# A change to a kernel

A Trainium2 kernel in raw Bass. Each change is traced through the code before it is run; then its result is given, and at the end why.

## The inputs

From the reference program:

~~~python
kernel_name = 'mk_flamingo_gated_d2_seqx_r4_20b055'
~~~

The reference program's inputs, by name, type and shape:

~~~text
x: float32 [8, 256, 512]
ctx_2048: float32 [8, 256, 512]
mask_SxS2_bc0: bool [256, 256]
mask_BxS2_bk0: bool [8, 256]
g_xattn: float32 [2]
g_ffn: float32 [2]
L0_xattn_Wq: float32 [512, 512]
L0_xattn_bq: float32 [512]
L0_xattn_Wk: float32 [128, 512]
L0_xattn_bk: float32 [128]
L0_xattn_Wv: float32 [128, 512]
L0_xattn_bv: float32 [128]
L0_xattn_Wo: float32 [512, 512]
L0_xattn_bo: float32 [512]
L0_ffn_w_fc: float32 [2048, 512]
L0_ffn_w_proj: float32 [512, 2048]
L1_xattn_Wq: float32 [512, 512]
L1_xattn_Wg: float32 [512, 512]
L1_xattn_bg: float32 [512]
L1_xattn_Wkv: float32 [1024, 512]
L1_xattn_Wo: float32 [512, 512]
L1_ffn_w12: float32 [8, 512, 512]
L1_ffn_w3: float32 [8, 512, 256]
L1_ffn_router_w: float32 [8, 512]
L1_ffn_expert_bias: float32 [8]
L1_ffn_sw1: float32 [2048, 512]
L1_ffn_sw2: float32 [2048, 512]
L1_ffn_sw3: float32 [512, 2048]
~~~

## The kernel

This version passes the check below. Parts that the changes do not touch are left out, as marked.

~~~python
from contextlib import ExitStack
import concourse.bass as bass
from concourse import mybir
F32 = mybir.dt.float32
F16 = mybir.dt.float16
U8 = mybir.dt.uint8
I32 = mybir.dt.int32
ALU = mybir.AluOpType
ACT = mybir.ActivationFunctionType
AX_X = mybir.AxisListType.X
P = 128
B, S, D = 8, 256, 512
# ... lines 13 to 15 left out
H0, G0, HD0 = 32, 8, 16
STK = 64
H1, HD1 = 16, 32
F0 = 2048
FS, E, FR = 2048, 8, 256
TOP = 2
NT = (B * S * TOP - E) // P + E
CH = 256
# ... lines 24 to 34 left out
def flamingo(nc, a, out, phases="ABCD"):
    with ExitStack() as ctx:
        used = {}
        def sb(name, shape, dt=F32, stack=None):
            used[name] = used.get(name, 0) + 1
            name = name if used[name] == 1 else f"{name}_{used[name]}"
            return (stack or ctx).enter_context(nc.sbuf_tensor(name, shape, dt))
# ... lines 42 to 59 left out
        bank = [ctx.enter_context(nc.psum_tensor(f"bank{i}", [P, 512], F32)) for i in range(8)]
        def bank16(i):
            return bank[i][:, :].bitcast(F16)
        X = sb("X", [P, TILES, D])
        ident = sb("ident", [P, P])
        ident16 = sb("ident16", [P, P], F16)
# ... lines 66 to 105 left out
        l_ch, l_var, l_rstd, l_nm, l_half = (sem("l_" + n) for n in ("chain", "var", "rstd", "nmean", "half"))
# ... lines 107 to 142 left out
        def ln_mean(dve, kind, b):
            l = nth[(kind, b)]
            dve.wait_ge(l_rstd, l + 1)
            nc.vector.scalar_tensor_tensor(out=n_mean[:, l % 2, :], in0=n_mv[:, l % 2, :, 0], scalar=-1.0,
                                           in1=n_rstd[:, l % 2, :], op0=ALU.mult, op1=ALU.mult).then_inc(l_nm, 1)
# ... lines 148 to 155 left out
        def split(pool, kind, b, t=0):
# ... lines 157 to 161 left out
            nc.gpsimd.tensor_tensor(fcut[:, j % RJ, 1, :], fx[:, j % RJ, :], fcut[:, j % RJ, 0, :],
                                    ALU.subtract).then_inc(j_lo, 1)
# ... lines 164 to 228 left out
def phase_a(nc, a, env):
    sem, bank, bank16, X, ident, ident16, tg = (env[k] for k in (
        "sem", "bank", "bank16", "X", "ident", "ident16", "tg"))
# ... lines 232 to 235 left out
    def sb(name, shape, dt=F32):
        return env["sb"](name, shape, dt, stack=st)
    KV = G0 * HD0
# ... lines 239 to 249 left out
    NST = 3
# ... lines 251 to 271 left out
    madd = sb("a_madd", [P, 2, S], F16)
    maddT = sb("a_maddT", [P, 2, S], F16)
    pad = sb("a_pad", [P, 2, B, 2])
    qs = sb("a_qs", [P, 2, H0, STK], F16)
    qT = sb("a_qT", [P, 2, H0 // 2, S], F16)
    ks = sb("a_ks", [P, 2, G0, 3, STK], F16)
# ... lines 278 to 287 stand in the diff
    pl = sb("a_pl", [P, NP, D], F16)
    rec = sb("a_rec", [P, 2, 2, 8])
    on = sb("a_on", [P, 2, 2, D])
# ... lines 291 to 298 stand in the diff
    x_in = [sem(f"n_x{i}") for i in range(3)]
    c_in = [sem(f"n_c{i}") for i in range(2)]
    w_in, o_in, g_tr, g_hi, g_lo = (sem("g_" + n) for n in ("in", "wo_in", "tr", "hi", "lo"))
    o_hi, o_lo, o_tp = (sem("o_" + n) for n in ("hi", "lo", "turned"))
    n_ch, n_var, n_rstd, n_nm, n_nrm, n_half = (sem("n_" + n) for n in (
        "chain", "var", "rstd", "nmean", "normed", "half"))
# ... lines 305 to 307 left out
    s_in = [sem(f"t_in{i}") for i in range(NST)]
    t_use, t_mag, t_part, t_tot, t_red, t_ch = (sem("t_" + n) for n in (
        "use", "mag", "part", "tot", "red", "chain"))
    t_tp = [sem(f"t_turned{i}") for i in range(2)]
# ... lines 312 to 330 stand in the diff
    def cut_piece(b, n):
        if 4 <= b < 7 and n in CUT_AT:
# ... lines 333 to 352 stand in the diff
        r, c = (i - 16) // 4, (i - 16) % 4
        return a["L0_ffn_w_proj"][r * P:(r + 1) * P, c * D:(c + 1) * D]
# ... lines 355 to 359 left out
    with nc.Block() as block:
        @block.sync
        def _(sp):
            def load_ctx(f):
                if f == 1:
                    sp.wait_ge(c_lo, 2)
                if f >= 2:
                    sp.wait_ge(x_lo, 2 * (f - 1))
                for t in range(2):
                    sp.dma_start(fbuf[:, t, :], ctx_tiles[:, 2 * f + t, :]).then_inc(c_in[t], 16)
            def place_ctx(f):
# ... lines 371 to 381 left out
            def place_x(f):
                if f >= 2:
                    sp.wait_ge(ev["Q1"], f - 1)
                for t in range(2):
                    sp.wait_ge(x_lo, 2 * (f - 1) + t + 1)
                    cols = slice(t * P, (t + 1) * P)
                    sp.dma_start_transpose(XTh[:, :, f % 2, cols], fcut[:, t, 0, :]).then_inc(x_tp[f % 2], 16)
                    sp.dma_start_transpose(XTl[:, :, f % 2, cols], fcut[:, t, 1, :]).then_inc(x_tp[f % 2], 16)
            def load_piece(l):
# ... lines 391 to 402 stand in the diff
            sp.dma_start(X[:, 0:2, :], x_tiles[:, 0:2, :]).then_inc(x_in[0], 16)
            load_ctx(0)
# ... lines 405 to 415 left out
            place_ctx(0)
            load_ctx(1)
            sp.dma_start(raw4[:, :, :], a["L0_xattn_Wo"].rearrange("(r p) c -> p r c", p=P)).then_inc(o_in, 16)
# ... lines 419 to 455 stand in the diff
        @block.tensor
        def _(pe):
            pe.sem_inc(ev["AV"], 4)
            def wait(n, b, count=1, per=1):
                pe.wait_ge(ev[n], b * per + count)
            def project(dst, xh, xl, w_h, w_l, b, tt, n, what):
# ... lines 462 to 467 left out
                nc.tensor.matmul(dst, ones2[:, :], bias[:, bias_of[what]], start=False, stop=True).then_inc(ev[n], 1)
            def q_of(b, tt):
                if tt:
# ... lines 471 to 508 stand in the diff
                for r in range(2):
                    last = nc.tensor.matmul(bk[:, r * S:(r + 1) * S], qT[:, par, 2 * g + r, tt * P:(tt + 1) * P],
# ... lines 511 to 532 stand in the diff
                wait("L", b, n + 3, NS)
                into = bank[BAV + g // 2 % 2]
                for r in range(2):
                    for qt in range(2):
# ... lines 537 to 547 stand in the diff
                wait("ON", b, G0 // 2 + 2, G0 // 2)
                for tt in range(2):
                    for k in range(KC):
                        last = nc.tensor.transpose(bank[BM + tt][:, k * P:(k + 1) * P], on[:, b % 2, tt, k * P:(k + 1) * P],
# ... lines 552 to 586 left out
            for k in range(2):
                for t in range(2):
                    last = nc.tensor.transpose(bank16(1)[:, k * S + t * P:k * S + (t + 1) * P],
                                               madd[:, t, k * P:(k + 1) * P], ident16[:, :])
            last.then_inc(k_tr, 1)
# ... lines 592 to 646 stand in the diff
        @block.scalar
        def _(act):
            act.sem_inc(ev["E"], 2)
            def wait(n, b, count=1, per=1):
                act.wait_ge(ev[n], b * per + count)
# ... lines 652 to 680 stand in the diff
                    nc.scalar.activation(oTh[:, tt], bank[BM + tt][:, :].rearrange("p (k c) -> p k c", k=KC), ACT.Copy)\
                      .then_inc(ev[f"hO{tt}"], 1)
            def normal(f, t):
                act.wait_ge(n_nm, f + 1)
                if f:
                    act.wait_ge(c_lo, 2 * f + 2)
                dst = fbuf[:, t, :] if f else stage[:, t, :]
                nc.scalar.activation(dst, X[:, 2 * f + t, :], ACT.Identity, bias=nmean[:, t:t + 1],
                                     scale=rstd[:, t:t + 1]).then_inc(n_nrm, 1)
            def absolute(i):
                act.wait_ge(s_in[i % NST], 16 * (i // NST) + 16)
# ... lines 692 to 695 left out
            def sign(i):
# ... lines 697 to 699 left out
                else:
                    act.wait_ge(t_use, NPIECE - 1 + i)
# ... lines 702 to 704 left out
            nc.scalar.activation(bias[0:1, :], brow[:, :], ACT.Copy).then_inc(k_bhi, 1)
            normal(0, 0)
            normal(0, 1)
            for g in range(8):
                act.wait_ge(g_tr, g + 1)
                if g < 2:
                    dst, src = XTh[:, :, 0, g * P:(g + 1) * P], bank[g][:, :].rearrange("p (k c) -> p k c", k=KC)
                elif g < 6:
                    dst, src = wqh[:, g - 2, :], bank[g][:, :]
                else:
                    dst, src = wkvh[:, 2 * (g - 6):2 * (g - 6) + 2, :], bank[g][:, :].rearrange("p (k c) -> p k c", k=2)
# ... lines 716 to 732 stand in the diff
                    if summed(b, n) is not None:
# ... lines 734 to 750 stand in the diff
        def _(pool):
            pool.sem_inc(ev["L"], 2)
# ... lines 753 to 756 left out
            def deviation(f):
                pool.wait_ge(n_var, f + 1)
                nc.gpsimd.tensor_tensor(rstd[:, :], ve[:, :], mhalf[:, :], ALU.pow).then_inc(n_rstd, 1)
            def ctx_high(f, t):
# ... lines 761 to 767 left out
            def ctx_low(f, t):
                pool.wait_ge(c_hi, 2 * f + t + 1)
                nc.gpsimd.tensor_tensor(fcut[:, t, 1, :], fbuf[:, t, :], fcut[:, t, 0, :],
                                        ALU.subtract).then_inc(c_lo, 1)
            def x_high(f, t):
                pool.wait_ge(n_nrm, 2 * f + t + 1)
                pool.wait_ge(c_tp[f % 2], ct_count(f))
                pool.wait_ge(c_wr, 64 * (f + 1))
                nc.gpsimd.tensor_copy(fcut[:, t, 0, :], fbuf[:, t, :]).then_inc(x_hi, 1)
            def x_low(f, t):
                pool.wait_ge(x_hi, 2 * (f - 1) + t + 1)
                nc.gpsimd.tensor_tensor(fcut[:, t, 1, :], fbuf[:, t, :], fcut[:, t, 0, :],
                                        ALU.subtract).then_inc(x_lo, 1)
            deviation(0)
            for t in range(2):
                ctx_high(0, t)
                ctx_low(0, t)
            deviation(1)
            for t in range(2):
                ctx_high(1, t)
                ctx_low(1, t)
# ... lines 789 to 812 stand in the diff
            for n, credit in (("ON", 2), ("M", 2)):
                dve.sem_inc(ev[n], credit)
            def wait(n, b, count=1, per=1):
                dve.wait_ge(ev[n], b * per + count)
            PER = G0 // 2
            nlink = Chain(dve, n_ch)
            tlink = Chain(dve, t_ch)
            def moments(f):
# ... lines 821 to 832 left out
            def mean(f):
                dve.wait_ge(n_rstd, f + 1)
                nc.vector.scalar_tensor_tensor(out=nmean[:, :], in0=mv[:, :, 0], scalar=-1.0, in1=rstd[:, :],
                                               op0=ALU.mult, op1=ALU.mult).then_inc(n_nm, 1)
            def magnitude(i):
                l = NPIECE + i
                dve.wait_ge(s_in[l % NST], 16 * (l // NST) + 16)
                m = i // 16
                nc.vector.tensor_scalar(stage[:, l % NST, :], stage[:, l % NST, :], scale[:, 2 + m:3 + m], ROUND,
                                        ALU.mult, ALU.add).then_inc(t_mag, 1)
            def scales():
# ... lines 844 to 847 left out
                nc.vector.tensor_tensor(scale[:, 6:7], scale[:, 1:2], tg[:, 2:3], ALU.mult).then_inc(t_red, 1)
            def low_q(b, tt):
                wait(f"hq{tt}", b)
                nc.vector.scalar_tensor_tensor(out=qs[:, tt, :, 2 * HD0:3 * HD0],
# ... lines 852 to 886 stand in the diff
                o = bank[BAV + p % 2][:, 0:16 * (HD0 + 1)].rearrange("p (t h c) -> p t h c", t=2, h=8)
                link(nc.vector.reciprocal(rec[:, p % 2], o[:, :, :, HD0]))
                if b >= 2 and p == 0:
                    wait("To1", b - 2)
                nc.vector.tensor_tensor(on[:, b % 2, :, p * P:(p + 1) * P].rearrange("p t (h c) -> p t h c", h=8),
                                        o[:, :, :, 0:HD0],
                                        rec[:, p % 2].unsqueeze(3).broadcast_to([P, 2, 8, HD0]), ALU.mult)\
                  .then_inc(ev["ON"], 1)
            def low_output(b):
                for tt in range(2):
                    wait(f"hO{tt}", b)
                    nc.vector.tensor_tensor(oTl[:, tt], bank[BM + tt][:, :].rearrange("p (k c) -> p k c", k=KC),
                                            oTh[:, tt], ALU.subtract).then_inc(ev[f"lO{tt}"], 1)
            def residual(b):
                for tt in range(2):
                    wait(f"O{tt}", b)
                    nc.vector.scalar_tensor_tensor(out=X[:, 2 * b + tt, :], in0=bank[BM + tt][:, :], scalar=tg[:, 0:1],
                                                   in1=X[:, 2 * b + tt, :], op0=ALU.mult, op1=ALU.add)\
                      .then_inc(ev[f"x{tt}"], 1)
# ... lines 906 to 912 stand in the diff
            nc.vector.memset(vv[:, :, :, :, HD0:HD0 + 1], 1.0)
            moments(0)
            mean(0)
            nc.vector.memset(ones2[:, :], 1.0)
            dve.wait_ge(k_bhi, 1)
            nc.vector.tensor_tensor(blow[:, :], brow[:, :], bias[0:1, :], ALU.subtract).then_inc(k_blo, 1)
            for g in range(8):
                dve.wait_ge(g_hi, g + 1)
                if g < 2:
                    cols = slice(g * P, (g + 1) * P)
                    dst, hi, src = XTl[:, :, 0, cols], XTh[:, :, 0, cols], bank[g][:, :].rearrange("p (k c) -> p k c", k=KC)
                elif g < 6:
                    dst, hi, src = wql[:, g - 2, :], wqh[:, g - 2, :], bank[g][:, :]
                else:
                    k = slice(2 * (g - 6), 2 * (g - 6) + 2)
                    dst, hi, src = wkvl[:, k, :], wkvh[:, k, :], bank[g][:, :].rearrange("p (k c) -> p k c", k=2)
                nc.vector.tensor_tensor(dst, src, hi, ALU.subtract).then_inc(g_lo, 1)
            dve.wait_ge(k_in, 32)
            nc.vector.tensor_scalar(padf[:, :], pad8[:, :], MASKED, None, ALU.mult).then_inc(k_pad, 1)
            nc.vector.tensor_scalar(madd[:, :, :], m8[:, :, :], MASKED, None, ALU.mult).then_inc(k_m, 1)
            dve.wait_ge(k_tr, 1)
            nc.vector.tensor_scalar(pad[:, :, :, 0], bank[0][:, 0:2 * B].rearrange("p (t b) -> p t b", t=2), -1.0, None,
                                    ALU.mult)
# ... lines 936 to 989 stand in the diff
def phase_b(nc, a, env):
    sem, bank, X, ident, tg = (env[k] for k in ("sem", "bank", "X", "ident", "tg"))
# ... lines 992 to 994 left out
    def sb(name, shape, dt=F32):
        return env["sb"](name, shape, dt, stack=st)
# ... lines 997 to 1035 left out
    with nc.Block() as block:
# ... lines 1037 to 1126 left out
        def _(act):
# ... lines 1128 to 1144 left out
            def high(n):
# ... lines 1146 to 1148 left out
                for g in range(NH):
                    cols = slice(g * D, (g + 1) * D)
                    nc.scalar.activation(hcut[:, n % 2, 0, cols], h32[:, n % 2, cols], ACT.Copy).then_inc(b_hi, 1)
            def high_weight(g):
                w, k = group(g)
                act.wait_ge(w_tr, g + 1)
                nc.scalar.activation(cwh[:, w, k, :], bank[6 + g % 2][:, :], ACT.Copy).then_inc(w_hi, 1)
# ... lines 1156 to 1248 left out
        def _(dve):
# ... lines 1250 to 1278 left out
            def moments(n):
                nc.vector.memset(hold[:, :], 0.0)
                link(nc.vector.bn_aggr(mv[:, n % 2, :], stats[:, n % 2, :, :].rearrange("p h s -> p (h s)")))
                nc.vector.tensor_scalar(ve[:, n % 2:n % 2 + 1], mv[:, n % 2, 1:2], 1e-6, None, ALU.add).then_inc(b_var, 1)
            def mean(n):
                dve.wait_ge(b_rs, n + 1)
                nc.vector.scalar_tensor_tensor(out=rs[:, n % 2, 1:2], in0=mv[:, n % 2, 0:1], scalar=-1.0,
                                               in1=rs[:, n % 2, 0:1], op0=ALU.mult, op1=ALU.mult).then_inc(b_nm, 1)
# ... lines 1287 to 1351 left out
def phase_c(nc, a, env):
    sem, bank, X, ident, tg = (env[k] for k in ("sem", "bank", "X", "ident", "tg"))
# ... lines 1354 to 1357 left out
    def sb(name, shape, dt=F32):
        return env["sb"](name, shape, dt, stack=st)
    WQ, WG, WK, WV, WO = range(5)
    GPH = P // HD1
    VW, AW = P + 1, P + GPH
# ... lines 1363 to 1367 left out
    vv = sb("c_v", [P, 2, KC, VW])
# ... lines 1369 to 1382 left out
    ev = {n: sem("c_" + n) for n in names}
    def ctx_rows(n):
        return slice(n * P, (n + 1) * P)
    def load_ctx(sp, b):
        for t in range(2):
            cols = slice(t * P, (t + 1) * P)
            sp.dma_start_transpose(CTh[:, :, b % 2, cols], ctx_hi[ctx_rows(2 * b + t), :]).then_inc(c_ct[b % 2], 16)
            sp.dma_start_transpose(CTl[:, :, b % 2, cols], ctx_lo[ctx_rows(2 * b + t), :]).then_inc(c_ct[b % 2], 16)
    with nc.Block() as block:
        @block.sync
        def _(sp):
# ... lines 1394 to 1402 left out
            def place_x(b):
                if b >= 2:
                    sp.wait_ge(ev["G1"], b - 1)
                for t in range(2):
                    cols = slice(t * P, (t + 1) * P)
                    env["place"](sp, "x", b, t, XTh[:, :, b % 2, cols], XTl[:, :, b % 2, cols])
# ... lines 1409 to 1461 left out
        def _(pe):
            pe.wait_ge(c_one, 1)
            def wait(n, b):
                pe.wait_ge(ev[n], b + 1)
# ... lines 1466 to 1481 left out
            for b in range(B):
# ... lines 1483 to 1495 left out
                for c in range(KC):
                    dst = bank[0][:, c * VW:(c + 1) * VW] if c < 3 else bank[1][:, 0:VW]
# ... lines 1498 to 1517 left out
                for tt in range(2):
                    wait(f"lG{tt}", b)
                    for c in range(KC):
                        qT = qq[:, c // 2, (c % 2) * 2 * P + tt * P:(c % 2) * 2 * P + (tt + 1) * P]
                        dst = bank[2 + tt][:, c * AW:(c + 1) * AW] if c < 3 else bank[6 + tt][:, 0:AW]
# ... lines 1523 to 1526 left out
        def _(act):
# ... lines 1528 to 1531 left out
            def high_output(b):
                for tt in range(2):
                    act.wait_ge(ev[f"OG{tt}"], b + 1)
                    if b:
                        act.wait_ge(ev[f"tO{tt}"], 32 * b)
                    nc.scalar.activation(ogc[:, tt, 0, :], og[:, tt, :], ACT.Copy).then_inc(ev["hO"], 1)
# ... lines 1538 to 1558 left out
            def wait(n, b):
                dve.wait_ge(ev[n], b + 1)
# ... lines 1561 to 1632 left out
def phase_d(nc, a, env):
    sem, bank, X, ident, tg, three = (env[k] for k in ("sem", "bank", "X", "ident", "tg", "three"))
    XTh, XTl, whs, wls, whd, wld, rows = (env[k] for k in ("XTh", "XTl", "whs", "wls", "whd", "wld", "rows"))
    st = ExitStack()
    def sb(name, shape, dt=F32, stack=None):
        return env["sb"](name, shape, dt, stack=stack or st)
    HC = FR // P
    JC = CH // P
    NS = FS // CH
# ... lines 1642 to 1644 left out
    LAST = NS - 1
# ... lines 1646 to 1683 left out
    before = sb("r_before", [P, TILES, E], F32, rst)
# ... lines 1685 to 1779 left out
        for tt in range(TPB):
# ... lines 1781 to 1802 left out
        for tt in range(TPB):
# ... lines 1804 to 2221 left out
~~~

## The check

Each version is built for the chip and then run in the instruction-level simulator with its race detector on. The run must end, and the outputs must be finite and agree with the reference within bounds. A version can fail by a data race, a semaphore race, a deadlock, NaN or inf, wrong values, a read of memory that it has not written, or a refusal by the build. The simulator fills memory that was never written with NaN and refuses most reads of bytes that still belong to an earlier tile.

## Change 1, to the kernel above

~~~diff
--- before.py
+++ after.py
@@ -278,10 +278,10 @@
     kn, kp = ks[:, :, :, 0, :], ks[:, :, :, 1, :]
     kT = sb("a_kT", [P, 2, 2 * G0, S], F16)
     VW = 2 * HD0 + 1
-    vv = sb("a_v", [P, 2, 2, G0, VW], F16)
-    mx = sb("a_mx", [P, 2, 2, H0 // 2])
-    nmx = sb("a_nmx", [P, 2, H0], F16)
-    nT = sb("a_nT", [H0, 2, P], F16)
+    vv = sb("a_v", [P, 3, 2, G0, VW], F16)
+    mx = sb("a_mx", [P, 2, 2, 2, H0 // 4])
+    nmx = sb("a_nmx", [P, 2, 2, H0 // 2], F16)
+    nT = sb("a_nT", [H0 // 2, 2, 2 * P], F16)
     NP = 4
     prob = sb("a_prob", [P, 2, D])
     ph = sb("a_ph", [P, NP, D], F16)
@@ -291,8 +291,8 @@
     oTh = sb("a_oTh", [P, 2, KC, P], F16)
     oTl = sb("a_oTl", [P, 2, KC, P], F16)
     names = ("Q0", "Q1", "KV0", "KV1", "hq0", "hq1", "lq0", "lq1", "hk0", "hk1",
-             "lk0", "lk1", "hv0", "hv1", "lv0", "lv1", "tq", "tk", "cq", "ck", "S", "M", "nm0", "nm1",
-             "nt", "nc", "ng", "ST", "E", "L", "AV", "ON", "To0", "To1", "hO0", "hO1", "lO0", "lO1", "O0", "O1", "x0", "x1", "ch")
+             "lk0", "lk1", "hv0", "hv1", "lv0", "lv1", "tq", "tk", "cq", "ck", "S", "M", "nm",
+             "nt", "nc", "ng0", "ng1", "ST", "E", "L", "AV", "ON", "To0", "To1", "hO0", "hO1", "lO0", "lO1", "O0", "O1", "x0", "x1", "ch")
     ev = {n: sem("a_" + n) for n in names}
     k_in, k_ch, k_pad, k_tr, k_m = (sem("k_" + n) for n in ("in", "chain", "pad", "tr", "mask"))
     k_bin, k_bhi, k_blo, k_bias = (sem("k_" + n) for n in ("bias_in", "bias_hi", "bias_lo", "bias"))
@@ -312,19 +312,19 @@
     NS = 2 * G0 * 2
     LAG = 3
     BST, BAV, BS, BM = 0, 2, 4, 6
-    PQ, PK = (0, 3), (1, 4)
-    TQ, TK = (6, 8), (7, 9)
-    FIRST, LAST = 10, 29
+    PQ, PK = (10, 14), (12, 16)
+    TURN0, TURN1 = 19, 0
+    NEG0, NEG1 = 18, 4
+    OTURN, OUT = 5, (7, 8)
     NORM = LAG + 8
-    OTURN, OUT = 11, (13, 14)
     NPIECE = 32
     ROUND = 12582912.0
-    SUM_AT = [15, 17, 19, 21, 23, 25, 27, 29]
-    CUT_AT = [15, 18, 20, 22, 26, 29]
+    SUM_AT = [1, 5, 9, 13, 17, 21, 25, 29]
+    CUT_AT = [1, 6, 11, 17, 23, 28]
     LAST_AT = [1, 3, 5, 7, 9, 11, 13, 15, 17, 19, 21, 23, 25, 27]
     def which(m):
         u = m % 16
-        return m // 16, 2 * (u // 4) + u % 2, u // 2 % 2
+        return u // 8, 4 * (m // 16) + 2 * (u // 4 % 2) + u % 2, u // 2 % 2
     def summed(b, n):
         if b < 4 and n in SUM_AT:
             return 8 * b + SUM_AT.index(n)
@@ -333,20 +333,13 @@
             return 6 * (b - 4) + CUT_AT.index(n)
         if b == 7 and n in LAST_AT:
             return 18 + LAST_AT.index(n)
-    def due(n):
-        if not FIRST <= n < LAST:
-            return range(0)
-        return range((n - FIRST) * NS // (LAST - FIRST), (n + 1 - FIRST) * NS // (LAST - FIRST))
-    NEGS = tuple(next(n for n in range(NS) if due(n).stop >= m) + 2 for m in (NS // 2, NS))
-    assert NEGS[1] < NS
-    NEGU = [max(u for u, n in enumerate(at) if n <= NEGS[0]) for at in (CUT_AT, SUM_AT)]
     def xt_count(f):
         return 64 * (f // 2 + f % 2)
     def ct_count(f):
         return 64 * (f // 2 + 1)
     def bodies(body):
         for b in range(B):
-            body(b, b % 2, b < B - 1)
+            body(b, b % 2, b < B - 1, b < B - 2)
     def wpiece(i):
         if i < 16:
             return a["L0_ffn_w_fc"][i * P:(i + 1) * P, :]
@@ -391,12 +384,12 @@
                 if l >= NST:
                     sp.wait_ge(t_use, l - NST + 1)
                 sp.dma_start(stage[:, l % NST, :], wpiece(l % NPIECE)).then_inc(s_in[l % NST], 16)
-            def place_maxima(b, tt):
-                sp.wait_ge(ev["nc"], 2 * b + tt + 1)
+            def place_maxima(b, h):
+                sp.wait_ge(ev["nc"], 2 * b + h + 1)
                 for half in range(2):
                     r = 4 * HD0 * half + NEG
-                    sp.dma_start(qT[r:r + 1, b % 2, :, tt * P:(tt + 1) * P],
-                                 nT[half * (H0 // 2):(half + 1) * (H0 // 2), tt, :]).then_inc(ev["ng"], 16)
+                    sp.dma_start(qT[r:r + 1, b % 2, 8 * h:8 * h + 8, :], nT[8 * half:8 * half + 8, h, :])\
+                      .then_inc(ev[f"ng{h}"], 16)
             def place_piece(i):
                 sp.wait_ge(t_use, NPIECE + i + 1)
                 sp.dma_start_transpose(whome(i), tern[:, i % 2, :]).then_inc(t_tp[i % 2], 16)
@@ -419,37 +412,40 @@
             place_ctx(1)
             sp.dma_start(X[:, 4:16, :], x_tiles[:, 4:16, :]).then_inc(x_in[2], 16)
             place_x(1)
+            load_ctx(2)
             for r in range(KC):
                 sp.wait_ge(o_lo, r + 1)
                 sp.dma_start_transpose(woh[:, :, r * P:(r + 1) * P], cut4[:, r, 0, :]).then_inc(o_tp, 16)
                 sp.dma_start_transpose(wol[:, :, r * P:(r + 1) * P], cut4[:, r, 1, :]).then_inc(o_tp, 16)
+            place_ctx(2)
             sp.wait_ge(g_tr, 2)
             for l in range(NST):
                 load_piece(l)
             sp.wait_ge(o_tp, 16 * 2 * KC)
             place_maxima(0, 0)
+            place_x(2)
             place_maxima(0, 1)
             for b in range(B):
-                f = b + 2
+                f = b + 3
                 if f < B:
                     load_ctx(f)
-                if b < 4:
-                    mine = [(None, 8 * b + j + NST) for j in range(8)]
-                else:
-                    mine = [(i, NPIECE + i + NST) for i in (range(6 * (b - 4), 6 * (b - 3)) if b < 7 else range(18, 32))]
-                if f < B:
-                    place_ctx(f)
-                for u, (i, l) in enumerate(mine):
-                    if u == len(mine) // 3 and f < B:
+                for n in range(NS):
+                    if b and n == NEG1 + 1:
+                        place_maxima(b, 1)
+                    if f < B and n == 10:
+                        place_ctx(f)
+                    if b + 1 < B and n == NEG0 + 1:
+                        place_maxima(b + 1, 0)
+                    if f < B and n == 22:
                         place_x(f)
+                    i = summed(b, n)
+                    if i is not None:
+                        load_piece(i + NST)
+                    i = cut_piece(b, n)
                     if i is not None:
                         place_piece(i)
-                    if l < 2 * NPIECE:
-                        load_piece(l)
-                    if b + 1 < B and u == NEGU[b < 4]:
-                        place_maxima(b + 1, 0)
-                if b + 1 < B:
-                    place_maxima(b + 1, 1)
+                        if NPIECE + i + NST < 2 * NPIECE:
+                            load_piece(NPIECE + i + NST)
             for i in range(2):
                 sp.wait_ge(t_tp[i], 16 * NPIECE // 2)
             sp.wait_ge(c_wr, 64 * B)
@@ -471,38 +467,52 @@
                     wait("lq0", b)
                 elif b:
                     pe.wait_ge(x_tp[b % 2], xt_count(b))
+                    wait("cq", b - 1, 4, 4)
+                if tt == 0 and b >= 2:
+                    wait("nc", b - 2, 2, 2)
+                if tt == 0 and b >= 3:
+                    wait("x0", b - 3)
                 project(bank[BM][:, :], XTh, XTl, wqh, wql, b, tt, f"Q{tt}", "q")
             def kv_of(b, tt):
                 if tt:
                     wait("lv0", b)
                 else:
                     pe.wait_ge(c_tp[b % 2], ct_count(b))
+                    if b:
+                        wait("ck", b - 1, 4, 4)
+                    if b >= 3:
+                        wait("x1", b - 3)
                 project(bank[BM + 1][:, 0:2 * KV], CTh, CTl, wkvh, wkvl, b, tt, f"KV{tt}", "kv")
-            def turn_q(b, tt):
-                for h in range(2):
-                    if tt:
-                        wait("ck", b, h + 1, 4)
-                    else:
-                        wait(("lq1", "lv1")[h], b)
-                    for j in range(8):
-                        c = qs[:, tt, 16 * h + 2 * j:16 * h + 2 * j + 2, :].rearrange("p h c -> p (h c)")
-                        last = nc.tensor.transpose(bank16(BM + h)[:, j * P:(j + 1) * P], c, ident16[:, :])
-                    last.then_inc(ev["tq"], 1)
-            def turn_k(b, tt):
-                wait(f"lk{tt}", b)
-                for h in range(2):
-                    wait("cq", b, 2 * tt + h + 1, 4)
-                    for j in range(8):
-                        c = ks[:, tt, 4 * h + j // 2, 1 - j % 2:3 - j % 2, :].rearrange("p d c -> p (d c)")
-                        last = nc.tensor.transpose(bank16(BM + h)[:, j * P:(j + 1) * P], c, ident16[:, :])
-                    last.then_inc(ev["tk"], 1)
+            def turn_q(b, tt, h):
+                if h == 0 and tt == 0:
+                    wait("lq0", b)
+                    wait("lq1", b)
+                    if b:
+                        wait("nc", b - 1, 1, 2)
+                else:
+                    wait("cq", b, 2 * h + tt, 4)
+                for j in range(8):
+                    c = qs[:, tt, 16 * h + 2 * j:16 * h + 2 * j + 2, :].rearrange("p h c -> p (h c)")
+                    last = nc.tensor.transpose(bank16(BM)[:, j * P:(j + 1) * P], c, ident16[:, :])
+                last.then_inc(ev["tq"], 1)
+            def turn_k(b, tt, h):
+                if h == 0 and tt == 0:
+                    wait("lk0", b)
+                    wait("lk1", b)
+                    wait("lv1", b)
+                else:
+                    wait("ck", b, 2 * h + tt, 4)
+                for j in range(8):
+                    c = ks[:, tt, 4 * h + j // 2, 1 - j % 2:3 - j % 2, :].rearrange("p d c -> p (d c)")
+                    last = nc.tensor.transpose(bank16(BM + 1)[:, j * P:(j + 1) * P], c, ident16[:, :])
+                last.then_inc(ev["tk"], 1)
             def scores(b, par, m):
                 tt, g, half = which(m)
                 bk = bank[BS + m % 2]
                 wait("M", b, m + 1, NS)
-                if m == 0:
-                    wait("ck", b, 4, 4)
-                    wait("cq", b, 4, 4)
+                if m % 16 == 0:
+                    wait("ck", b, 2 + m // 8, 4)
+                    wait("cq", b, 2 + m // 8, 4)
                 if half == 0:
                     nc.tensor.matmul(bk[:, :].rearrange("p (r k) -> p r k", r=2), ident16[:, :],
                                      madd[:, tt, :].unsqueeze(1).broadcast_to([P, 2, S]), start=True, stop=True)
@@ -511,22 +521,24 @@
                                             kT[:, par, 2 * g + half, :], start=False, stop=True,
                                             skip_group_check=True)
                 last.then_inc(ev["S"], 1)
-            def turn_maxima(b, tt):
-                wait(f"nm{tt}", b)
-                if b >= 2:
-                    wait(f"x{tt}", b - 2)
-                nc.tensor.transpose(bank16(BM + tt)[0:H0, 0:P], nmx[:, tt, :], ident16[:, :]).then_inc(ev["nt"], 1)
+            def turn_maxima(b, h):
+                wait("nm", b, h + 1, 2)
+                for tt in range(2):
+                    last = nc.tensor.transpose(bank16(BM)[0:H0 // 2, tt * P:(tt + 1) * P], nmx[:, h, tt, :], ident16[:, :])
+                last.then_inc(ev["nt"], 1)
             def turned_scores(b, par, n):
                 g, half, kc = n // 4, n // 2 % 2, n % 2
                 bk = bank[BST + n % 2]
                 wait("E", b, n + 1, NS)
+                if n % 16 == 0:
+                    wait(f"ng{n // 16}", b, 32, 32)
                 if half == 0:
                     nc.tensor.matmul(bk[:, :].rearrange("p (r k) -> p r k", r=2), ident16[:, :],
                                      maddT[:, kc, :].unsqueeze(1).broadcast_to([P, 2, S]), start=True, stop=True)
                 nc.tensor.matmul(bk[:, :], kT[:, par, 2 * g + half, kc * P:(kc + 1) * P],
                                  qT[:, par, 2 * g:2 * g + 2, :].rearrange("p r q -> p (r q)"),
                                  start=False, stop=True, skip_group_check=True).then_inc(ev["ST"], 1)
-            def times_v(b, par, n):
+            def times_v(b, n):
                 g, half, kc = n // 4, n // 2 % 2, n % 2
                 if n % 8 == 0:
                     wait("ON", b, g // 2 + 1, G0 // 2)
@@ -537,11 +549,11 @@
                         c = (((qt * 2 + g % 2) * 2 + r) * 2 + half) * (HD0 + 1)
                         q = slice((2 * r + qt) * P, (2 * r + qt + 1) * P)
                         first = n % 8 == 0 and r == 0 and qt == 0
-                        nc.tensor.matmul(into[:, c:c + HD0 + 1], ph[:, n % NP, q], vv[:, par, kc, g, 0:HD0 + 1],
+                        nc.tensor.matmul(into[:, c:c + HD0 + 1], ph[:, n % NP, q], vv[:, b % 3, kc, g, 0:HD0 + 1],
                                          start=first, stop=False, skip_group_check=True)
-                        nc.tensor.matmul(into[:, c:c + HD0], ph[:, n % NP, q], vv[:, par, kc, g, HD0 + 1:VW],
+                        nc.tensor.matmul(into[:, c:c + HD0], ph[:, n % NP, q], vv[:, b % 3, kc, g, HD0 + 1:VW],
                                          start=False, stop=False, skip_group_check=True)
-                        last = nc.tensor.matmul(into[:, c:c + HD0 + 1], pl[:, n % NP, q], vv[:, par, kc, g, 0:HD0 + 1],
+                        last = nc.tensor.matmul(into[:, c:c + HD0 + 1], pl[:, n % NP, q], vv[:, b % 3, kc, g, 0:HD0 + 1],
                                                 start=False, stop=(kc == 1), skip_group_check=True)
                 last.then_inc(ev["AV"], 1)
             def turn_output(b):
@@ -592,55 +604,84 @@
             kv_of(0, 0)
             q_of(0, 1)
             kv_of(0, 1)
-            for tt in range(2):
-                wait(f"lq{tt}", 0)
-                turn_q(0, tt)
-                turn_k(0, tt)
+            for h in range(2):
+                for tt in range(2):
+                    turn_q(0, tt, h)
+                    turn_k(0, tt, h)
             for m in range(NS):
+                if m in (2, 10):
+                    q_of(1, m // 8)
+                if m in (6, 14):
+                    kv_of(1, m // 8)
+                if m == 18:
+                    wait("lq1", 1)
+                    turn_maxima(0, 0)
+                if m in (20, 24):
+                    turn_q(1, (m - 20) // 4, 0)
+                if m in (22, 26):
+                    turn_k(1, (m - 22) // 4, 0)
                 scores(0, 0, m)
-            turn_maxima(0, 0)
+            wait("cq", 1, 2, 4)
             turn_maxima(0, 1)
             pe.wait_ge(k_ch, 3)
-            def body(b, par, more):
-                nx = b + 1
-                wait("ng", b, 64, 64)
-                wait("lv0", b)
-                wait("lv1", b)
+            def body(b, par, more, more2):
                 if b == 4:
+                    wait("ck", b + 1, 2, 4)
                     pe.wait_ge(t_part, 1)
                     nc.tensor.matmul(bank[BM + 1][:, 0:2], ones[:, :], sums[:, :], start=True,
                                      stop=True).then_inc(t_tot, 1)
-                for n in range(NS + LAG):
-                    if n < NS:
-                        turned_scores(b, par, n)
+                for n in range(NS):
+                    if n == 0:
+                        wait("lv0", b)
+                        wait("lv1", b)
+                    turned_scores(b, par, n)
                     if n >= LAG:
-                        times_v(b, par, n - LAG)
+                        times_v(b, n - LAG)
+                    elif b:
+                        times_v(b - 1, NS + n - LAG)
+                    if more:
+                        scores(b + 1, 1 - par, n)
+                        if n in (TURN1, TURN1 + 2):
+                            if b == 0 and n == TURN1:
+                                wait("nc", 0, 2, 2)
+                            turn_q(b + 1, (n - TURN1) // 2, 1)
+                        if n in (TURN1 + 1, TURN1 + 3):
+                            if b == 4 and n == TURN1 + 1:
+                                pe.wait_ge(t_red, 1)
+                            turn_k(b + 1, (n - TURN1) // 2, 1)
+                    if b and n == NEG1:
+                        if more:
+                            wait("cq", b + 1, 4, 4)
+                        turn_maxima(b, 1)
                     if b and n == OTURN:
                         if more:
-                            wait("cq", nx, 4, 4)
-                            wait("ck", nx, 4, 4)
+                            wait("ck", b + 1, 4, 4)
+                        wait("nc", b, 2, 2)
+                        if b >= 2:
+                            wait("x1", b - 2)
                         turn_output(b - 1)
                     if b and n in OUT:
                         output(b - 1, OUT.index(n))
-                    if not more:
+                    if more and n == NEG0:
+                        if more2:
+                            wait("lq1", b + 2)
+                        elif b:
+                            wait("x0", b - 1)
+                        turn_maxima(b + 1, 0)
+                    if not more2:
                         continue
                     for tt in range(2):
                         if n == PQ[tt]:
-                            q_of(nx, tt)
+                            q_of(b + 2, tt)
                         if n == PK[tt]:
-                            if b == 4 and tt == 0:
-                                pe.wait_ge(t_red, 1)
-                            kv_of(nx, tt)
-                        if n == TQ[tt]:
-                            wait(f"lq{tt}", nx)
-                            turn_q(nx, tt)
-                        if n == TK[tt]:
-                            turn_k(nx, tt)
-                    for m in due(n - 1):
-                        scores(nx, 1 - par, m)
-                    if n in NEGS:
-                        turn_maxima(nx, NEGS.index(n))
+                            kv_of(b + 2, tt)
+                        if n == TURN0 + 2 * tt:
+                            turn_q(b + 2, tt, 0)
+                        if n == TURN0 + 2 * tt + 1:
+                            turn_k(b + 2, tt, 0)
             bodies(body)
+            for n in range(NS - LAG, NS):
+                times_v(B - 1, n)
             turn_output(B - 1)
             for tt in range(2):
                 output(B - 1, tt)
@@ -652,29 +693,29 @@
             def high_q(b, tt):
                 wait(f"Q{tt}", b)
                 if b:
-                    wait("tq", b - 1, 2 * tt + 2, 4)
+                    wait("tq", b - 1, tt + 3, 4)
                 nc.scalar.activation(qs[:, tt, :, 0:2 * HD0].rearrange("p h (r c) -> p h r c", r=2),
                                      bank[BM][:, :].rearrange("p (h c) -> p h c", h=H0).unsqueeze(2)
                                      .broadcast_to([P, H0, 2, HD0]), ACT.Copy, scale=HD0 ** -0.5)\
                   .then_inc(ev[f"hq{tt}"], 1)
-            def high_kv(b, par, tt):
+            def high_kv(b, tt):
                 wait(f"KV{tt}", b)
                 if b:
-                    wait("tk", b - 1, 2 * tt + 2, 4)
+                    wait("tk", b - 1, tt + 3, 4)
                 k4 = bank[BM + 1][:, 0:KV].rearrange("p (g c) -> p g c", g=G0).unsqueeze(2).broadcast_to([P, G0, 2, HD0])
                 p4, n4 = (t[:, tt, :, 0:3 * HD0].rearrange("p g (r c) -> p g r c", r=3)[:, :, 0:3:2, :] for t in (kp, kn))
-                nc.scalar.activation(vv[:, par, tt, :, 0:HD0], bank[BM + 1][:, KV:2 * KV].rearrange("p (g c) -> p g c", g=G0),
+                nc.scalar.activation(vv[:, b % 3, tt, :, 0:HD0], bank[BM + 1][:, KV:2 * KV].rearrange("p (g c) -> p g c", g=G0),
                                      ACT.Copy).then_inc(ev[f"hv{tt}"], 1)
                 if b == 0:
                     act.wait_ge(k_ch, 2)
                 nc.scalar.activation(ks[:, tt, :, 0:2, ONE], pad[:, tt, b:b + 1, :].broadcast_to([P, G0, 2]), ACT.Copy)
                 nc.scalar.activation(p4, k4, ACT.Copy)
                 nc.scalar.activation(n4, k4, ACT.Copy, scale=-1.0).then_inc(ev[f"hk{tt}"], 1)
-            def take_maxima(b, tt):
-                wait("nt", b, tt + 1, 2)
+            def take_maxima(b, h):
+                wait("nt", b, h + 1, 2)
                 if b:
-                    act.wait_ge(ev["ng"], 64 * b)
-                nc.scalar.activation(nT[:, tt, :], bank16(BM + tt)[0:H0, 0:P], ACT.Copy).then_inc(ev["nc"], 1)
+                    act.wait_ge(ev[f"ng{h}"], 32 * b)
+                nc.scalar.activation(nT[:, h, :], bank16(BM)[0:H0 // 2, 0:2 * P], ACT.Copy).then_inc(ev["nc"], 1)
             def high_output(b):
                 for tt in range(2):
                     wait(f"To{tt}", b)
@@ -716,17 +757,20 @@
                 nc.scalar.activation(dst, src, ACT.Copy).then_inc(g_hi, 1)
             for tt in range(2):
                 high_q(0, tt)
-                high_kv(0, 0, tt)
+                high_kv(0, tt)
             normal(1, 0)
             normal(1, 1)
+            for tt in range(2):
+                high_q(1, tt)
+                high_kv(1, tt)
             take_maxima(0, 0)
+            normal(2, 0)
+            normal(2, 1)
             take_maxima(0, 1)
-            def body(b, par, more):
+            def body(b, par, more, more2):
                 for n in range(NS):
-                    if b and n == OTURN + 1:
-                        high_output(b - 1)
                     wait("ST", b, n + 1, NS)
-                    wait("AV", b, n + 1, NS)
+                    act.wait_ge(ev["AV"], b * NS + n + 1)
                     wait("L", b, n + 1, NS)
                     nc.scalar.activation(ph[:, n % NP, :], bank[BST + n % 2][:, :], ACT.Exp)
                     nc.scalar.activation(prob[:, n % 2, :], bank[BST + n % 2][:, :], ACT.Exp).then_inc(ev["E"], 1)
@@ -734,17 +778,21 @@
                         absolute(summed(b, n))
                     if cut_piece(b, n) is not None:
                         sign(cut_piece(b, n))
-                    if b + 2 < B and n in (11, 13):
-                        normal(b + 2, (n - 11) // 2)
-                    if not more:
+                    if b and n == NEG1:
+                        take_maxima(b, 1)
+                    if b and n == OTURN:
+                        high_output(b - 1)
+                    if more and n == NEG0:
+                        take_maxima(b + 1, 0)
+                    if b + 3 < B and n in (11, 13):
+                        normal(b + 3, (n - 11) // 2)
+                    if not more2:
                         continue
                     for tt in range(2):
                         if n == PQ[tt] + 1:
-                            high_q(b + 1, tt)
+                            high_q(b + 2, tt)
                         if n == PK[tt] + 1:
-                            high_kv(b + 1, 1 - par, tt)
-                    if n in NEGS:
-                        take_maxima(b + 1, NEGS.index(n))
+                            high_kv(b + 2, tt)
             bodies(body)
             high_output(B - 1)
         @block.gpsimd
@@ -789,24 +837,31 @@
             for t in range(2):
                 x_high(1, t)
                 x_low(1, t)
+            for t in range(2):
+                ctx_high(2, t)
+                ctx_low(2, t)
             pool.wait_ge(o_in, 16)
             for r in range(KC):
                 nc.gpsimd.tensor_copy(cut4[:, r, 0, :], raw4[:, r, :]).then_inc(o_hi, 1)
                 pool.wait_ge(o_hi, r + 1)
                 nc.gpsimd.tensor_tensor(cut4[:, r, 1, :], raw4[:, r, :], cut4[:, r, 0, :], ALU.subtract).then_inc(o_lo, 1)
+            deviation(2)
+            for t in range(2):
+                x_high(2, t)
+                x_low(2, t)
             FRONT = {2: (ctx_high, 0), 4: (ctx_low, 0), 7: (ctx_high, 1), 9: (ctx_low, 1),
                      14: (x_high, 0), 16: (x_low, 0), 19: (x_high, 1), 21: (x_low, 1)}
-            def body(b, par, more):
+            def body(b, par, more, more2):
                 for n in range(NS):
                     pool.wait_ge(ev["E"], b * NS + n + 3)
                     nc.gpsimd.tensor_tensor(pl[:, n % NP, :], prob[:, n % 2, :], ph[:, n % NP, :],
                                             ALU.subtract).then_inc(ev["L"], 1)
-                    if b + 2 < B:
-                        if n == 1:
-                            deviation(b + 2)
+                    if b + 3 < B:
+                        if n == 5:
+                            deviation(b + 3)
                         if n in FRONT:
                             part_of, t = FRONT[n]
-                            part_of(b + 2, t)
+                            part_of(b + 3, t)
             bodies(body)
         @block.vector
         def _(dve):
@@ -852,35 +907,35 @@
                                                in0=bank[BM][:, :].rearrange("p (h c) -> p h c", h=H0), scalar=HD0 ** -0.5,
                                                in1=qs[:, tt, :, 0:HD0], op0=ALU.mult, op1=ALU.subtract)\
                   .then_inc(ev[f"lq{tt}"], 1)
-            def low_kv(b, par, tt):
+            def low_kv(b, tt):
                 wait(f"hk{tt}", b)
                 k3 = bank[BM + 1][:, 0:KV].rearrange("p (g c) -> p g c", g=G0)
                 nc.vector.tensor_tensor(kn[:, tt, :, HD0:2 * HD0], kp[:, tt, :, 0:HD0], k3, ALU.subtract)
                 nc.vector.tensor_tensor(kp[:, tt, :, HD0:2 * HD0], k3, kp[:, tt, :, 0:HD0],
                                         ALU.subtract).then_inc(ev[f"lk{tt}"], 1)
                 wait(f"hv{tt}", b)
-                nc.vector.tensor_tensor(vv[:, par, tt, :, HD0 + 1:VW],
+                nc.vector.tensor_tensor(vv[:, b % 3, tt, :, HD0 + 1:VW],
                                         bank[BM + 1][:, KV:2 * KV].rearrange("p (g c) -> p g c", g=G0),
-                                        vv[:, par, tt, :, 0:HD0], ALU.subtract).then_inc(ev[f"lv{tt}"], 1)
-            def take(b, par, tt, what):
-                dst, n, c = (qT, "tq", "cq") if what == "q" else (kT, "tk", "ck")
-                for h in range(2):
-                    wait(n, b, 2 * tt + h + 1, 4)
-                    nc.vector.tensor_copy(dst[:, par, 8 * h:8 * h + 8, tt * P:(tt + 1) * P],
-                                          bank16(BM + h).rearrange("p (j q) -> p j q", j=8)).then_inc(ev[c], 1)
+                                        vv[:, b % 3, tt, :, 0:HD0], ALU.subtract).then_inc(ev[f"lv{tt}"], 1)
+            def take(b, tt, h, what):
+                dst, src, n, c = (qT, BM, "tq", "cq") if what == "q" else (kT, BM + 1, "tk", "ck")
+                wait(n, b, 2 * h + tt + 1, 4)
+                nc.vector.tensor_copy(dst[:, b % 2, 8 * h:8 * h + 8, tt * P:(tt + 1) * P],
+                                      bank16(src).rearrange("p (j q) -> p j q", j=8)).then_inc(ev[c], 1)
             def maxima(b, m):
                 tt, g, half = which(m)
+                h = m // 16
                 wait("S", b, m + 1, NS)
-                nc.vector.tensor_reduce(mx[:, tt, half, 2 * g:2 * g + 2],
+                nc.vector.tensor_reduce(mx[:, h, tt, half, 2 * (g % 4):2 * (g % 4) + 2],
                                         bank[BS + m % 2][:, :].rearrange("p (r k) -> p r k", r=2), AX_X, ALU.max)\
                   .then_inc(ev["M"], 1)
                 if m % 16 == 15:
                     wait("M", b, m + 3, NS)
                     if b:
-                        wait("nt", b - 1, tt + 1, 2)
-                    nc.vector.tensor_scalar(nmx[:, tt, :], mx[:, tt, :, :].rearrange("p e h -> p (e h)"), -1.0, None,
-                                            ALU.mult)\
-                      .then_inc(ev[f"nm{tt}"], 1)
+                        wait("nt", b - 1, h + 1, 2)
+                    nc.vector.tensor_scalar(nmx[:, h, :, :].rearrange("p t e -> p (t e)"),
+                                            mx[:, h].rearrange("p t e j -> p (t e j)"), -1.0, None, ALU.mult)\
+                      .then_inc(ev["nm"], 1)
             def normalise(link, b, p):
                 wait("AV", b, 8 * p + 8 + NP, NS)
                 wait("ON", b, p + 1, G0 // 2)
@@ -906,7 +961,7 @@
             klink = Chain(dve, k_ch)
             nc.vector.memset(qs[:, :, :, :], 0.0)
             nc.vector.memset(ks[:, :, :, :, :], 0.0)
-            klink(nc.vector.memset(mx[:, :, :], 0.0))
+            klink(nc.vector.memset(mx[:, :, :, :, :], 0.0))
             nc.vector.memset(qs[:, :, :, ONE:ONE + 1], 1.0)
             nc.vector.memset(kp[:, :, :, NEG:NEG + 1], 1.0)
             nc.vector.memset(kn[:, :, :, NEG:NEG + 1], -1.0)
@@ -936,54 +991,68 @@
             klink(nc.vector.tensor_copy(pad[:, :, :, 1], bank[0][:, 0:2 * B].rearrange("p (t b) -> p t b", t=2)))
             dve.wait_ge(k_tr, 2)
             klink(nc.vector.tensor_copy(maddT[:, :, :], bank16(1)[:, 0:2 * S].rearrange("p (t q) -> p t q", t=2)))
+            moments(1)
+            mean(1)
             for tt in range(2):
                 low_q(0, tt)
-                low_kv(0, 0, tt)
-            for tt in range(2):
-                take(0, 0, tt, "q")
-                take(0, 0, tt, "k")
-            moments(1)
-            mean(1)
+                low_kv(0, tt)
+            for h in range(2):
+                for tt in range(2):
+                    take(0, tt, h, "q")
+                    take(0, tt, h, "k")
             for m in range(NS):
+                if m == 4:
+                    moments(2)
+                if m == 8:
+                    mean(2)
+                if m in (4, 12):
+                    low_q(1, m // 8)
+                if m in (8, 16):
+                    low_kv(1, m // 8 - 1)
+                if m in (21, 25):
+                    take(1, (m - 21) // 4, 0, "q")
+                if m in (23, 27):
+                    take(1, (m - 23) // 4, 0, "k")
                 maxima(0, m)
-            def body(b, par, more):
+            def body(b, par, more, more2):
                 link = Chain(dve, ev["ch"], b * PER)
-                nx = b + 1
                 if b == 4:
                     scales()
                 for n in range(NS):
+                    if b and n == 3:
+                        normalise(old[0], b - 1, G0 // 2 - 1)
+                    if n >= NORM and (n - NORM) % 8 == 0:
+                        normalise(link, b, (n - NORM) // 8)
                     if b and n == OTURN + 1:
                         low_output(b - 1)
                     if b and n == OUT[1] + 1:
                         residual(b - 1)
-                    if n >= NORM and (n - NORM) % 8 == 0:
-                        normalise(link, b, (n - NORM) // 8)
-                    if b + 2 < B and n == 0:
-                        moments(b + 2)
-                    if b + 2 < B and n == 3:
-                        mean(b + 2)
+                    if b + 3 < B and n == 4:
+                        moments(b + 3)
+                    if b + 3 < B and n == 8:
+                        mean(b + 3)
                     if cut_piece(b, n) is not None:
                         magnitude(cut_piece(b, n))
-                    if not more:
+                    if more:
+                        maxima(b + 1, n)
+                        if TURN1 <= n < TURN1 + 4:
+                            take(b + 1, (n - TURN1) // 2, 1, "qk"[(n - TURN1) % 2])
+                    if not more2:
                         continue
                     for tt in range(2):
                         if n == PQ[tt] + 1:
-                            low_q(nx, tt)
+                            low_q(b + 2, tt)
                         if n == PK[tt] + 1:
-                            low_kv(nx, 1 - par, tt)
-                    for tt in range(2):
-                        if n == TQ[tt]:
-                            take(nx, 1 - par, tt, "q")
-                        if n == TK[tt]:
-                            take(nx, 1 - par, tt, "k")
-                    for m in due(n):
-                        maxima(nx, m)
-                normalise(link, b, G0 // 2 - 1)
-                assert link.n == PER, link.n
+                            low_kv(b + 2, tt)
+                    if TURN0 <= n < TURN0 + 4:
+                        take(b + 2, (n - TURN0) // 2, 0, "qk"[(n - TURN0) % 2])
+                old[0] = link
                 if b == 3:
                     dve.wait_ge(t_use, NPIECE)
                     nc.vector.reduce_sum(sums[:, :], part[:, :].rearrange("p (m u) -> p m u", m=2), AX_X).then_inc(t_part, 1)
+            old = [None]
             bodies(body)
+            normalise(old[0], B - 1, G0 // 2 - 1)
             low_output(B - 1)
             residual(B - 1)
     st.close()
~~~

### Trace

1. Hunks in order.
   - Buffers: `vv` goes to 3 slots. `mx`, `nmx` and `nT` are reindexed by head half h.
   - Semaphores: `nm0/nm1` become `nm`, and `ng` becomes `ng0/ng1`.
   - Constants: new PQ, PK, TURN0/1, NEG0/1, OTURN, OUT, SUM_AT and CUT_AT. `which` is reordered. `bodies` passes `more2`.
   - SP: `place_maxima` goes by h, and ctx/x run one batch further ahead (b+3).
   - PE: new waits in `q_of` and `kv_of`. `turn_q` and `turn_k` go by (tt,h), on banks 6 and 7. `times_v` uses `b % 3` and carries its tail into the next body.
   - ACT, Pool and DVE: matching positions, a longer prologue, and `normalise` of p=3 at n=3 of the next body.

2. Shapes. `mx[:, h]` is [P,2,2,8] and flattens to 32; `nmx[:, h]` is [P,2,16] and also flattens to 32. The transpose of [128,16] fills partitions 0..15 of bank 6, columns tt*128, and `nT` is [16,2,256]. The DMA moves 8x256 elements on both sides. Row 8h+j with j=2(g%4)+r equals 2g+r, and partition 64*half+NEG matches e=8*half+j. Growth is 1056 B (`vv`) plus 512 B (`nT`) per partition; the total cannot be formed. The semaphore count is unchanged.

3. `which`: u=0..3 gives (g0,half0), (g1,half0), (g0,half1), (g1,half1) on banks 4,5,4,5. Half 1 must accumulate on its own half 0 in the same bank, and it does. m=0..15 covers tt 0,1 and g 0..3, each half once; m≥16 covers g 4..7. Waits at m=0 and 16 are `cq`,`ck` ≥ 4b+2 and 4b+4, and the take order is (tt0,h0),(tt1,h0),(tt0,h1),(tt1,h1). Closed.

4. Is row NEG of `qT` overwritten before `scores` has read it? `place_maxima(b+1,0)` needs `nc` ≥ 2(b+1)+1, which needs `turn_maxima(b+1,0)` at PE n=18, after scores m=0..15. It touches rows 0..7 only. h=1 follows `nm` ≥ 2b+2, after m=31. The reads wait `ng0`,`ng1` ≥ 32b+32 at n=0 and n=16, two DMAs of 16 each, the full count. Closed.

5. Does `take(b+2,·,0)` hit `qT[b%2]` while body b still reads it? `turned_scores(b,n)` reads rows 0..7 for n<16. `turn_q(b+2,0,0)` is at n=19 and the take waits its `tq`. The Trainium skill says matmuls complete in program order, so that increment covers the earlier reads. `kT` follows the same pattern. The h=1 rows are rewritten at n=0..3 of the following body, after n=31. Closed.

6. `vv` slot: `high_kv(b+2)` writes slot (b+2)%3, which is (b-1)%3. Its last reader is `times_v(b-1, 31)` at PE n=2 of body b. `high_kv` waits `KV0`, made by `kv_of` at n=12. Closed by that wait.

7. Bank 6 in body b:
   - `turn_q(b+1,0,1)` at n=0 waits `cq` 2, and n=2 waits `cq` 3.
   - `turn_maxima(b,1)` at n=4 waits `cq(b+1,4,4)`.
   - `turn_output` at n=5 waits `nc(b,2,2)`.
   - Outputs are at 7 and 8, and `residual` at DVE n=9. `q_of(b+2,0)` at n=10 waits `x0` of (b+2)-3=b-1.
   - q tt1 waits `lq0`, `turn_maxima(b+1,0)` waits `lq1(b+2)`, and `turn_q(b+2,0,0)` waits `nc(b+1,1,2)`.
   
   Every handover has a wait. In body 0, `turn_q(1,0,1)` adds `nc(0,2,2)`.

8. Bank 7: `turn_k` at n=1,3 is followed by `ck(b+1,4,4)` before `turn_output`. `kv_of(b+2,0)` at 12 waits `x1(b-1)`, 16 waits `lv0`, and 20 waits `lk0`,`lk1`,`lv1`. In body 4 the sums matmul waits `ck(5,2,4)`, and `turn_k` waits `t_red`. Closed.

9. Tails of bank 6. In body 6 `turn_maxima(7,0)` waits `x0(5)`. In body 7 `turn_maxima(7,1)` has no `cq` wait; could ACT still be reading `turn_maxima(7,0)`? PE already waited `ng0(7)`, whose DMA waited `nc`. `turn_output(6)` waits `x1(5)`. The final `turn_output(7)` waits all of ON, and the last `normalise` follows `residual(6)` on DVE. Closed.

10. AV and ON counts. ACT at n wants `AV` ≥ 32b+n+1 with credit 4, so `times_v` up to n-4: at n=0 up to 28 of b-1, given at PE n=31; at n=4, `times_v(b,0)` at PE n=3. `normalise(b-1,3)` at DVE n=3 wants `AV` full, given at PE n=2. `times_v(b,8)` at PE n=11 wants 4b normalises, complete at DVE n=3. The last one wants 7*32+36=260=256+4. The old `link` ends at 4b before the new one starts at 4b. Closed.

11. Overwrites of `qs` and `ks`: `high_q(b,tt)` waits `tq` ≥ 4(b-1)+tt+3, the h=1 turn of that tt; `tk` likewise. `nmx[h]` waits `nt(b-1,h+1,2)`, and `nT[h]` waits `ng{h}` ≥ 32b. Closed.

12. Prologue deadlock? DVE: moments(2) at m=4, `mean(2)` at m=8, which waits Pool's `deviation(2)`. Pool reaches that after `ctx_low(2)` and the Wo cuts. Those need `load_ctx(2)` (`x_lo` ≥ 2, from `x_low(1)`), which rests on `normal(1)`, on `c_lo` 4 and `n_nm` 2. None needs maxima m≥8. `q_of(1,0)` at m=2 precedes `low_q(1,0)` at 4, `kv_of` at 6 precedes 8, 10 precedes 12, and 14 precedes 16; turns at 20..26 precede takes at 21..27. `take_maxima(0,0)` follows PE m=18. Then `normal(2)` lets `x_high(2)` run, which needs `place_ctx(2)`, issued earlier on SP. No cycle.

13. `rstd`/`nmean` rewritten under `normal`? `deviation(2)` follows `x_high(1,1)` on Pool, which waited `n_nrm` ≥ 4; `mean(2)` waits `n_rstd`. In body b, `deviation(b+3)` follows `x_high(b+2,1)` likewise. The guards inside `moments` are left out; `ve` is read by `deviation`, whose end `mean` waits for before the next `moments`. Closed.

14. Steady front: moments n=4, deviation n=5, mean n=8, ctx parts 2..9, `normal` at 11 and 13, x parts 14..21. SP: `place_ctx` at 10 and `place_x` at 22. `load_ctx(b+3)` waits `x_lo` ≥ 2(b+2), produced in the previous body. `place_x(b+3)` wants `Q1` ≥ b+2, already met. Each producer stands at a smaller n. The first lines of `ctx_high` and `place_ctx` are left out.

15. Pieces: SP `load_piece(i+3)` waits `t_use` ≥ i+1, given at ACT's same n. Body 3 ends with l=34, and `magnitude(0..2)` uses l=32..34. The piece waits that `place_maxima(b+1,0)` at SP n=19 follows are on ACT n≤17, so the pieces close no loop. DVE's `t_use` ≥ 32 needs ACT n=29 of body 3, which needs nothing DVE does later.

16. No fault was found. The riskiest new access is the third `vv` slot rewritten two batches ahead, closed by the `KV0` wait after the carried `times_v`. Next is bank 6, closed by `wait("x0", b - 3)` and the `nc` waits. The forecast is a pass; what remains is space, whose total cannot be formed, and the unprinted guards.

Verdict before the run: it passes the check (chance of passing: 83 in 100).

### Result

The version passed the check. It also gave the right result on a Trainium2 chip.

## Why change 1 passed

A near version failed with a semaphore race:

~~~text
SemaphoreRace: SP (I-174) increments semaphore 142:a_ng from 32 to 48 and is not ordered after PE (I-924)'s wait for it >= 32, which can be met by SP (I-164) (incremented it to 16), SP (I-165) (incremented it to 32) and also by SP (I-165) (incremented it to 32) and this update: on hardware the wait may pass after either.
~~~

From that version to this one:

~~~diff
--- before.py
+++ after.py
@@ -293,5 +293,5 @@
     names = ("Q0", "Q1", "KV0", "KV1", "hq0", "hq1", "lq0", "lq1", "hk0", "hk1",
              "lk0", "lk1", "hv0", "hv1", "lv0", "lv1", "tq", "tk", "cq", "ck", "S", "M", "nm",
-             "nt", "nc", "ng", "ST", "E", "L", "AV", "ON", "To0", "To1", "hO0", "hO1", "lO0", "lO1", "O0", "O1", "x0", "x1", "ch")
+             "nt", "nc", "ng0", "ng1", "ST", "E", "L", "AV", "ON", "To0", "To1", "hO0", "hO1", "lO0", "lO1", "O0", "O1", "x0", "x1", "ch")
     ev = {n: sem("a_" + n) for n in names}
     k_in, k_ch, k_pad, k_tr, k_m = (sem("k_" + n) for n in ("in", "chain", "pad", "tr", "mask"))
@@ -390,5 +390,5 @@
                     r = 4 * HD0 * half + NEG
                     sp.dma_start(qT[r:r + 1, b % 2, 8 * h:8 * h + 8, :], nT[8 * half:8 * half + 8, h, :])\
-                      .then_inc(ev["ng"], 16)
+                      .then_inc(ev[f"ng{h}"], 16)
             def place_piece(i):
                 sp.wait_ge(t_use, NPIECE + i + 1)
@@ -532,5 +532,5 @@
                 wait("E", b, n + 1, NS)
                 if n % 16 == 0:
-                    wait("ng", b, 32 + 2 * n, 64)
+                    wait(f"ng{n // 16}", b, 32, 32)
                 if half == 0:
                     nc.tensor.matmul(bk[:, :].rearrange("p (r k) -> p r k", r=2), ident16[:, :],
@@ -715,5 +715,5 @@
                 wait("nt", b, h + 1, 2)
                 if b:
-                    act.wait_ge(ev["ng"], 64 * b)
+                    act.wait_ge(ev[f"ng{h}"], 32 * b)
                 nc.scalar.activation(nT[:, h, :], bank16(BM)[0:H0 // 2, 0:2 * P], ACT.Copy).then_inc(ev["nc"], 1)
             def high_output(b):
~~~

The easiest place to break is the count on the row of maxima. SP issues `place_maxima(0, 0)` and `place_maxima(0, 1)` before body 0, and PE's first wait sits at `n == 0` of body 0. Nothing orders the second pair of DMAs after the first pair's increments, or after that wait, because both `turn_maxima` calls for batch 0 precede it.

In the near version both halves increment `ng`. The message shows the wait for >= 32 and the updates to 16, 32 and 48. I-164 and I-165 are likely the h = 0 pair, and I-174 the first h = 1 DMA. The rule is the message's own. The Trainium skill's DMA page explains the hardware side: a DMA increments in parts from up to 16 engines, so a later DMA's parts can fill the count before an earlier one has landed.

Here `.then_inc(ev[f"ng{h}"], 16)` and `wait(f"ng{n // 16}", b, 32, 32)` give each half its own count. The next `ng0` increments need `nc` >= 2b+3, which follows `turn_maxima(b + 1, 0)` at PE n = 18, after the n = 0 wait. The next `ng1` increments follow `turn_maxima(b + 1, 1)` at n = 4 of the next body, after the n = 16 wait. ACT's `act.wait_ge(ev[f"ng{h}"], 32 * b)` precedes its own `nc` increment. The near version on a chip was not run.

The trace in hindsight. The forecast was right. Step 4 comes nearest to deciding it: it has the 32b+32 thresholds, "two DMAs of 16 each, the full count", and the `nc` chain through PE n = 18. It asks about overwritten data, though. It does not ask whether a later increment could meet the same wait, and it leaves out that both pairs for batch 0 can be issued before PE's first wait is met. Step 16 ranks the `vv` slot and bank 6 highest, while the near version broke on the semaphore.

The recounts hold: 1056 B and 512 B, 260 = 256 + 4, l = 32 to 34.

Steps 13 and 14 rested partly on left-out lines, and step 2 left the space total open. The pass settles these doubts for this program.

To carry over. When DMAs issued in halves feed separate waits, check each threshold for a later half's increments already in flight, the prologue included. Give each half its own semaphore unless the later issue is ordered after the earlier wait or after the increments which that wait counts.
